# A change to a kernel

A Trainium2 kernel in raw Bass. Each change is traced through the code before it is run; then its result is given, and at the end why.

## The inputs

From the reference program:

~~~python
kernel_name = 'mk_recurrent_d1_jaxref_r2_0768df'
_drawn_inputs = setup_inputs
def setup_inputs(seed: int=0):
    np.random.seed(seed)
    _w = jnp.asarray
    def _L0_attn_setup():
        import jax, jax.numpy as jnp
        import numpy as np
        B, T, D, R = (8, 1024, 1024, 4)
        key = jax.random.key(seed)
        ks = jax.random.split(key, 9)
        u = jax.random.normal(ks[0], (B, T, D), dtype=jnp.float32)
        a = 3.0 + 0.2 * jax.random.uniform(ks[1], (D,), dtype=jnp.float32)
        b = 0.02 * jax.random.normal(ks[2], (D,), dtype=jnp.float32)
        c = 0.02 * jax.random.normal(ks[3], (D,), dtype=jnp.float32)
        d = 0.02 * jax.random.normal(ks[4], (D,), dtype=jnp.float32)
        gate_w = jax.random.normal(ks[5], (D, D), dtype=jnp.float32) / np.float32(np.sqrt(D))
        gate_b = jnp.zeros((D,), dtype=jnp.float32)
        d_lr_u = 0.02 * jax.random.normal(ks[6], (D, R), dtype=jnp.float32)
        d_lr_v = 0.02 * jax.random.normal(ks[7], (R, D), dtype=jnp.float32)
        return {'u': u, 'a': a, 'b': b, 'c': c, 'd': d, 'gate_w': gate_w, 'gate_b': gate_b, 'd_lr_u': d_lr_u, 'd_lr_v': d_lr_v}
    _L0_attn_in = _L0_attn_setup()
    def _L0_ffn_setup():
        import jax, jax.numpy as jnp
        import numpy as np
        TOP_K = 2
        key = jax.random.key(seed)
        ks = jax.random.split(key, 5)
        B, S, D, INTER, E = (4, 1024, 1024, 1024, 8)
        x = jax.random.normal(ks[0], (B, S, D), dtype=jnp.float32)
        w1 = jax.random.normal(ks[1], (INTER, D), dtype=jnp.float32) * (1.0 / np.sqrt(D))
        w3 = jax.random.normal(ks[2], (INTER, INTER), dtype=jnp.float32) * (1.0 / np.sqrt(INTER))
        w2 = jax.random.normal(ks[3], (D, INTER), dtype=jnp.float32) * (1.0 / np.sqrt(INTER))
        wr = jax.random.normal(ks[4], (E, D), dtype=jnp.float32) * (1.0 / np.sqrt(D))
        return {'x': x, 'w1': w1, 'w3': w3, 'w2': w2, 'wr': wr}
    _L0_ffn_in = _L0_ffn_setup()
    _d = {'L0_attn_u': _L0_attn_in['u'], 'L0_attn_a': _L0_attn_in['a'], 'L0_attn_b': _L0_attn_in['b'], 'L0_attn_c': _L0_attn_in['c'], 'L0_attn_d': _L0_attn_in['d'], 'L0_attn_gate_w': _L0_attn_in['gate_w'], 'L0_attn_gate_b': _L0_attn_in['gate_b'], 'L0_attn_d_lr_u': _L0_attn_in['d_lr_u'], 'L0_attn_d_lr_v': _L0_attn_in['d_lr_v'], 'L0_ffn_w1': _L0_ffn_in['w1'], 'L0_ffn_w3': _L0_ffn_in['w3'], 'L0_ffn_w2': _L0_ffn_in['w2'], 'L0_ffn_wr': _L0_ffn_in['wr']}
    _x0 = _d['L0_attn_u']
    _d['L0_attn_u'] = jax.random.normal(jax.random.fold_in(jax.random.key(seed), 1), (4, 1024, 1024), dtype=_x0.dtype)
    del _x0
    return _d
def setup_inputs(seed=0):
    import zlib
    import numpy as np
    out = dict(_drawn_inputs(seed))
    spreads = {'L0_attn_gate_b': (0.0, 0.8)}
    factors = {'L0_attn_a': 8.0,
     'L0_attn_b': 8.0,
     'L0_attn_c': 8.0,
     'L0_attn_gate_w': 4.385,
     'L0_attn_d_lr_u': 8.0,
     'L0_attn_d_lr_v': 8.0,
     'L0_ffn_w1': 7.842,
     'L0_ffn_w3': 2.955,
     'L0_ffn_wr': 8.0}
    for name, (base, spread) in spreads.items():
        noise = np.random.default_rng([zlib.crc32(name.encode()), seed]).standard_normal(out[name].shape)
        drawn = base * np.exp(spread * noise) if base else spread * noise
        out[name] = jnp.asarray(drawn.astype(out[name].dtype))
    for name, factor in factors.items():
        out[name] = (out[name] * factor).astype(out[name].dtype)
    return out
~~~

## The kernel

This version passes the check below. Parts that the changes do not touch are left out, as marked.

~~~python
from contextlib import ExitStack
import concourse.bass as bass
from concourse import mybir
P = 128
D = 1024
KT = D // P
TOK = 4096
SEQ = 1024
UT = 1024
HT = 512
E = 8
RANK = 4
EPS = 1e-5
Q = 32
NQ = P // Q
QC = D // NQ
NU = 4
GATE = 4
# ... lines 19 to 21 left out
RAW = 2
SOURCE = {L2: 2, L2 + 1: 3, L2 + 2: 0, L2 + 3: 1}
FOLDED = tuple(n for n in SOURCE if SOURCE[n] < RAW)
JOBS = [(u, r) for u in (2, 3, 0, 1) for r in range(KT)] + [("wr", 0)]
JOBS += [("w1", r) for r in range(KT)]
PLACES = 9
BANKS = 5
# ... lines 29 to 34 stand in the diff
CA, CB, CC, CD, CG, CU, CV, CW, CN = 0, 8, 16, 24, 32, 40, 72, 104, 360
CHAINS = ((0, 1), (2,), (3, 4), (5, 6))
# ... lines 37 to 39 left out
BLK = {"a": (0, 0), "c": (1, 0), "b": (0, 1), "d": (1, 1)}
# ... lines 41 to 69 left out
        self.eng = eng
        self.seen = {}
    def wait_ge(self, sem, value):
        if value > self.seen.get(id(sem), 0):
            self.seen[id(sem)] = value
            self.eng.wait_ge(sem, value)
def counts(*names):
    return {name: k + 1 for k, name in enumerate(names)}
# ... lines 78 to 97 left out
HI = counts(*((0, i) for i in (2, 4, 5, 6)), *((n, i) for n in range(1, NN) for i in range(7)))
LO = HI
TS = counts(*((0, k) for k in (2, 4, 1)), *((n, k) for n in range(1, NN) for k in (1, 2, 4, 3)))
SS = counts(*((0, k) for k in (1, 2, 4)), *((w, k) for w in (1, 2) for k in (1, 3, 2, 4)))
WH = counts(*((0, p) for p in (4, 2, 5, 6)), *((1, p) for p in range(5)), (2, 0), (1, 5), (2, 1), (1, 6),
            *((2, p) for p in range(2, 7)))
WO = counts(*((0, p) for p in (2, 4, 5, 6)), *((w, p) for w in (1, 2) for p in range(7)))
# ... lines 105 to 110 stand in the diff
BACK = (counts(*range(RAW, GATE)), counts(*range(RAW, GATE), *((n, h) for n in FOLDED for h in range(2))))
PIECES = {"a": 4, "c": 2}
PART = counts(*((b, k) for b in "ac" for k in range(PIECES[b])))
HALVES = (slice(0, 2), slice(2, 4))
def program(nc, x, xT, xa, wB, w11, w1, wr, w2T, small, out):
    loads, loaded = {}, [0] * PLACES
    for n in range(NN):
        for b in "acbd" if n else "bd":
# ... lines 119 to 125 left out
    for n in range(NN):
        for c, chain in enumerate(chains(n)):
            for j in range(4):
                b = (4 * (4 * n + c + (n > 0)) + j) % BANKS
                for i in chain:
                    bank[(n, i, j)] = b
                    before_in_bank[(n, i, j)] = held[b]
# ... lines 133 to 138 stand in the diff
    pr_d = nc.dram_tensor("pr_d", (P, RANK), F32).ap()
    with ExitStack() as ctx:
        def sb(name, shape, dt=F32):
            return ctx.enter_context(nc.sbuf_tensor(name, shape, dt))
        def ps(name, shape):
            return ctx.enter_context(nc.psum_tensor(name, shape, F32))
        def sem(name):
            return ctx.enter_context(nc.semaphore(name))
        def both(name):
            with nc.sbuf_tensor(name + "f", [P, 4, HT], F32) as f:
                pass
# ... lines 150 to 156 stand in the diff
                with nc.sbuf_tensor("tail", [P, 4, HT], F32) as tail:
                    pass
            X.append(both(f"x{q}"))
        s1 = sb("s1", [P, 4, HT])
        u3 = sb("u3", [P, 4, HT])
        rows = sb("rows", [P, 2, D])
        bcs = [sb(f"bc{h}", [P, 2, HT]) for h in range(2)]
        cst = sb("cst", [P, CN])
        L = sb("L", [P, TOK // P, E])
        lg = sb("lg", [P, KT * Q])
        mhalf = sb("mhalf", [P, 4])
        iota = sb("iota", [P, E])
        mvu = sb("mvu", [P, 2 * NU, Q])
        nm = sb("nm", [P, 1])
        acs = sb("acs", [P, 2 * NU, 2, 4])
        ws = sb("ws", [P, KT])
        wrs = sb("wrs", [P, 1])
        sw = sb("sw", [P, E])
        hb = sb("hb", [P, KT])
        aa = sb("aa", [P, KT])
# ... lines 177 to 182 stand in the diff
        y = sb("y", [P, KT, Q])
        mvs = sb("mvs", [P, Q])
        def w_f(p, part):
            return W[p][part][0][:, :, :]
        def w_r(p, part):
            return W[p][part][1][:, :, :]
        def w_from(w, p):
            return {0: w_f(2, 1), 1: w_f(6, 1), 2: w_f(6, 0)}.get(p, w_f(p, 1)) if w == 0 else w_f(p, 1)
        def piece(buf, c0, m, n):
            return buf[:, c0:c0 + m * n].rearrange("p (m n) -> p m n", n=n)
        Pz = bcs[0][:, :, :].rearrange("p a n -> p (a n)").rearrange("p (t q) -> p t q", q=Q)
# ... lines 194 to 204 left out
        wr32 = cst[:, CW:CW + KT * Q].rearrange("p (k e) -> p k e", e=Q)
# ... lines 206 to 211 left out
        lgp = [ps(f"lgp{i}", [P, HT]) for i in range(2)]
# ... lines 213 to 217 left out
        s_cst = sem("s_cst")
        s_po = sem("s_po")
        s_pz = sem("s_pz")
        s_xs = [sem(f"s_xs{b}") for b in "acbd"]
# ... lines 222 to 234 left out
        s_td = sem("s_td")
        s_hq = sem("s_hq")
# ... lines 237 to 242 stand in the diff
        s_s = sem("s_s")
        s_sws = sem("s_sws")
# ... lines 245 to 247 left out
        s_mm = sem("s_mm")
# ... lines 249 to 258 left out
        s_lq = sem("s_lq")
        s_rt = sem("s_rt")
# ... lines 261 to 297 left out
        def xf(n, name):
            return X[PLACE[n][name][0]][0][:, :, :]
        def xr(n, name):
            return X[PLACE[n][name][0]][1][:, :, :]
        def in_group(v, q):
            return v.rearrange("p (j q i) -> p q j i", q=NQ, i=Q)[:, q, :, :]
        def done(g):
            return 4 * (g + 1)
        def vacated(on, n, name):
# ... lines 307 to 313 left out
            elif was == "T1":
                on.wait_ge(s_t, TS[(0, 1)])
                on.wait_ge(s_lq, LQ[(0, "b")])
# ... lines 317 to 319 left out
            else:
                on.wait_ge(s_mm, done(was))
        def raw_in(on, n, b):
            if n == 0 and b in "ac":
                for s in s_x0[b]:
                    on.wait_ge(s, 16)
            elif RAW <= n < GATE:
                on.wait_ge(s_ln, LN[(n, b)])
            elif n in FOLDED:
                on.wait_ge(s_fs, FOLD[(n, b)])
            else:
                loaded_in(on, n, b)
# ... lines 332 to 336 left out
        def w_in(on, w, i):
# ... lines 338 to 342 left out
            else:
                on.wait_ge(s_wo, WO[(w, i)])
        def part_in(on, b, k):
            on.wait_ge(s_xo0, PART[(b, k)])
# ... lines 347 to 352 stand in the diff
            return 8 * n + 4 * i + j + 1
        def sl(n, i, j):
            return 12 * (n - RAW) + 4 * (i - 4) + j + 1
        def c_buf(n, i, j):
            if i == 1 and n >= L2:
                return xf(n, "p")[:, j, :]
# ... lines 359 to 362 left out
            return xf(n, "o")[:, j, :] if n < L2 else xt[:, j, :]
# ... lines 364 to 415 left out
        def _(eng):
            on = Waits(eng)
            def row(q):
                if q >= 2:
                    job_done(on, q - 2)
                of, r = JOBS[q]
# ... lines 422 to 428 left out
                eng.dma_start(job_buf(q)[0:E, :] if of == "wr" else job_buf(q), src).then_inc(s_row[q % 2], 16)
            def sums_out():
                job_done(on, JOBS.index(("wr", 0)))
                eng.dma_start(sw_d, wrs[0:E, :]).then_inc(s_sws, 16)
# ... lines 433 to 435 left out
            def first_block(b, k):
                src = xa[k] if b == "a" else part(xT[BATCH[0], 1, 0], b, k)
                eng.dma_start(part(xf(0, b), b, k), src).then_inc(s_x0[b][k], 16)
            def first_weights(b, k):
                eng.dma_start(part(w_from(0, 1), b, k), part(wB[0, 0, 1], b, k)).then_inc(s_w0[b][k], 16)
            def weights(w, p, o, k):
                if w:
                    on.wait_ge(s_mm, done(7 * ((GATE, L2)[w - 1] - 1) + p))
                eng.dma_start(w_f(p, 1), wB[w, o - 1, k - 1]).then_inc(s_wl[p], 16)
            def load(n, b):
                kh, h = BLK[b]
# ... lines 447 to 449 left out
                elif n == GATE:
                    on.wait_ge(s_xs["acbd".index(b)], 16)
# ... lines 452 to 457 left out
                eng.dma_start(xf(n, b), src).then_inc(s_pl[loads[(n, b)][0]], 16)
            def save(b):
                raw_in(on, RAW, b)
                kh, h = BLK[b]
                eng.dma_start(xh_d[kh, h], xf(RAW, b)).then_inc(s_xs["acbd".index(b)], 16)
            def stats_out(s):
                on.wait_ge(s_mvs, MV[s])
                to = mv_d[s].rearrange("r (t q i) -> q (r t) i", q=NQ, i=Q)
                for q in range(NQ):
                    eng.dma_start(to[q], mvs[Q * q:Q * q + 8, :]).then_inc(s_mvd, 16)
            def stats_back(n, h):
                s = 2 * n + h if n < GATE else 2 * SOURCE[n] + h
                on.wait_ge(s_mvd, 16 * NQ * MV[s])
# ... lines 471 to 488 left out
            def keep_back(k):
                n, i = KEPT[k]
                o, h = OUT_OF[i]
                on.wait_ge(s_mm, done(HOME[k][3]))
# ... lines 493 to 498 stand in the diff
            def parts_back():
                on.wait_ge(s_ps, 16)
                eng.dma_start(bcs[1][:, 1, :], pr_d.rearrange("p r -> (p r)").partition_broadcast(P)).then_inc(s_at, 16)
            def copy(s):
                r0, r1 = max(E, s * P), (s + 1) * P
# ... lines 504 to 512 left out
            eng.dma_start(cst[:, :], small).then_inc(s_cst, 16)
# ... lines 514 to 516 left out
            for t in range(4, len(TILES)):
# ... lines 518 to 568 left out
                        row(q)
                if (n, p, j) in turned_at:
# ... lines 571 to 576 stand in the diff
                    sums_back()
                if (n, p, j) in save_at:
# ... lines 579 to 583 left out
                if n == NN - 1:
                    if at == (4, 0):
# ... lines 586 to 588 left out
                        for q in range(NQ):
                            eng.dma_start(x8[rows8[q], :], x[0:E, q * QC:(q + 1) * QC]).then_inc(s_x8, 16)
                    if at == (2, 0):
                        on.wait_ge(s_mm, done(7 * (NN - 1) + 1))
# ... lines 593 to 595 left out
                    if at == (4, 1):
                        on.wait_ge(s_oz, 1)
                        on.wait_ge(s_yt, 1)
                        for q in range(NQ):
                            for g in range(NQ):
                                eng.dma_start(y8[rows8[q], :].rearrange("e (k c) -> e k c", c=P)[:, :, Q * g:Q * (g + 1)],
# ... lines 602 to 605 left out
            for q in range(NQ - 1):
                eng.dma_start(out[0:E, q * QC:(q + 1) * QC], fin[rows8[q], :]).then_inc(s_out, 16)
            on.wait_ge(s_cp, 16 * (TOK // P))
            on.wait_ge(s_out, 16 * NQ)
        @block.gpsimd
        def _(eng):
            on = Waits(eng)
            eng.memset(mhalf[:, :], -0.5).then_inc(s_po, 1)
# ... lines 614 to 619 stand in the diff
                ins.then_inc(s_po, 1)
                on.wait_ge(s_po, count[0])
            def deviations(s):
                job_done(on, 4 * MV[s] - 1)
                eng.tensor_scalar(mvu[:, s, 0:4], acs[:, s, 0, :], 1.0 / D, None, ALU.mult)
                link(eng.tensor_scalar(mvu[:, s, 4:8], acs[:, s, 1, :], 1.0 / D, EPS, ALU.mult, ALU.add))
# ... lines 626 to 630 left out
            eng.memset(y[:, :, E:Q], 0.0).then_inc(s_y, 1)
            on.wait_ge(s_mm, done(TAIL_AFTER))
            eng.memset(tb[:, 0:D + QC], 0.0).then_inc(s_oz, 1)
        @block.scalar
        def _(eng):
            on = Waits(eng)
            count = [0]
            def link(ins):
                count[0] += 1
                ins.then_inc(s_ac, 1)
                on.wait_ge(s_ac, count[0])
# ... lines 642 to 645 left out
            def row_sums(q):
                job_loaded(on, q)
                of, r = JOBS[q]
                buf = job_buf(q)
                if of == "w1":
                    eng.activation(buf, buf, ACT.Copy, accum_out=ws[:, r:r + 1]).then_inc(s_st2, 1)
                    return
                if of == "wr":
                    eng.activation(buf[0:E, :], buf[0:E, :], ACT.Copy, accum_out=wrs[0:E, :]).then_inc(s_st2, 1)
# ... lines 655 to 659 left out
            def first_block(b, k):
                on.wait_ge(s_x0[b][k], 16)
                eng.activation(part(xr(0, "h" + "01"[b == "c"]), b, k), part(xf(0, b), b, k), ACT.Copy).then_inc(s_xh0, 1)
            def first_weights(b, k):
                p = "ac".index(b)
                on.wait_ge(s_w0[b][k], 16)
                if (b, k) == ("a", 0):
                    eng.activation(w_r(0, 0)[:, 0, 2 * P:HT], w_from(0, 0)[:, 0, 2 * P:HT], ACT.Copy).then_inc(s_wh0, 1)
                    return
                eng.activation(part(w_r(p, 0), b, k), part(w_from(0, p), b, k), ACT.Copy).then_inc(s_wh0, 1)
            def high3(e):
                vacated(on, 0, "h3")
# ... lines 672 to 677 stand in the diff
                eng.activation(w_r(3, 0)[:, of, :], w_f(3, 1)[:, of, :], ACT.Copy).then_inc(s_wq, 1)
            def activated(n, b):
                on.wait_ge(s_fd, FOLD[(n, b)])
                eng.activation(xf(n, b), xf(n, b), ACT.Silu, scale=-1.0).then_inc(s_fs, 1)
            def high(n, i):
                vacated(on, n, f"h{i}")
                if i in (0, 1, 6):
                    raw_in(on, n, x_from(n, i))
                else:
                    on.wait_ge(s_t, TS[(n, {2: 2, 3: 3, 4: 4, 5: 1}[i])])
                eng.activation(xr(n, f"h{i}"), xf(n, x_from(n, i)), ACT.Copy).then_inc(s_hi, 1)
            def weights(w, p):
# ... lines 690 to 693 left out
                if (w, p) == (0, 6):
                    on.wait_ge(s_wo, WO[(0, 2)])
                eng.activation(w_r(p, 0), w_from(w, p), ACT.Copy).then_inc(s_wh, 1)
            def evict(n, i, j):
                bk = main[bank[(n, i, j)]][:, :]
                if i == 0:
                    on.wait_ge(s_mm, mm(n, i, j))
                    if n:
                        c_gone(on, n - 1, 6, j)
                    eng.activation(s1[:, j, :], bk, ACT.Copy).then_inc(s_pa, 1)
                elif (n, i) == (0, 3):
                    on.wait_ge(s_mm, mm(n, i, j))
                    c_gone(on, 0, 1, j)
                    eng.activation(u3[:, j, :], bk, ACT.Copy).then_inc(s_p3, 1)
                elif i == 1:
                    on.wait_ge(s_mm, mm(n, i, j))
# ... lines 710 to 713 left out
                    if n == GATE:
                        on.wait_ge(s_hb, 1)
                        eng.activation(c_buf(n, i, j), bk, ACT.Tanh, bias=hb[:, j:j + 1], scale=0.5).then_inc(s_pa, 1)
                    elif n < RAW:
                        eng.activation(c_buf(n, i, j), bk, ACT.Copy).then_inc(s_pa, 1)
                    else:
                        eng.activation(c_buf(n, i, j), bk, ACT.Silu).then_inc(s_pa, 1)
                elif i in OUT_OF and n >= RAW:
                    on.wait_ge(s_pv, pv(n, i, j))
                    c, o = c_buf(n, i, j), OUT_OF[i][0]
                    if n == GATE:
                        on.wait_ge(s_hb, 1)
                        eng.activation(c, c, ACT.Tanh, bias=hb[:, 4 * o + j:4 * o + j + 1], scale=0.5).then_inc(s_sl, 1)
# ... lines 727 to 751 left out
            for t in range(4, len(TILES)):
# ... lines 753 to 757 left out
                if n == 0:
# ... lines 759 to 774 left out
                    if at == (6, 2):
                        high(1, 1)
# ... lines 777 to 782 stand in the diff
                    if at == (0, 0):
                        activated(n, "b")
# ... lines 785 to 788 left out
                if at == (0, 0) and n == GATE:
                    on.wait_ge(s_cst, 16)
                    eng.activation(hb[:, :], cst[:, CG:CG + KT], ACT.Copy, scale=0.5).then_inc(s_hb, 1)
                    eng.activation(aa[:, :], cst[:, CA:CA + KT], ACT.Tanh).then_inc(s_hb, 1)
                if at == (1, 0) and n == GATE:
                    on.wait_ge(s_dl, 1)
                    eng.activation(th, dl, ACT.Tanh, scale=0.5).then_inc(s_th, 1)
# ... lines 796 to 838 left out
            eng.dma_start(out[0:E, q * QC:(q + 1) * QC], fin[rows8[q], :]).then_inc(s_out, 16)
        @block.tensor
        def _(eng):
# ... lines 842 to 850 left out
            def first_product(k):
                xh, xl = xr(0, "h0"), xr(0, "l0")
                wh, wl = w_r(0, 0), w_r(0, 1)
                out_of = [main[bank[(0, 0, j)]][:, :] for j in range(4)]
                js = [slice(j * P, (j + 1) * P) for j in range(4)]
                if k == 3:
                    part_in(on, "a", k)
                    for j in range(4):
                        three(out_of[j], wh[:, k, js[j]], wl[:, k, js[j]], xh[:, k, :], xl[:, k, :], False,
                              False).then_inc(s_mm, 1)
# ... lines 861 to 877 left out
            def second_product(k):
                xh, xl = xr(0, "h1"), xr(0, "l1")
                wh, wl = w_r(1, 0), w_r(1, 1)
                part_in(on, "c", k * PIECES["c"] // 4)
                for j in range(4):
                    bank_free(on, 0, 1, j)
                    js = slice(j * P, (j + 1) * P)
                    ins = three(main[bank[(0, 1, j)]][:, :], wh[:, k, js], wl[:, k, js], xh[:, k, :], xl[:, k, :],
                                False, k == 3)
                    if k == 3:
                        ins.then_inc(s_mm, 1)
            def product(n, i, j):
# ... lines 890 to 893 left out
                    w_in(on, w, i)
                    x_in(on, n, i)
# ... lines 896 to 901 stand in the diff
                        on.wait_ge(s_wz, k // 2 + 1)
                        on.wait_ge(s_lz, k // 2 + 1)
                    first, last = begins and k == 0, ends and k == 3
                    if n < L2:
                        ins = three(o, wh[:, k, js], wl[:, k, js], xh[:, k, :], xl[:, k, :], first, last)
                    else:
                        ins = three(o, xh[:, k, js], xl[:, k, js], wh[:, k, :], wl[:, k, :], first, last)
                ins.then_inc(s_mm, 1)
            def logits(n, b):
                kh, h = BLK[b]
                on.wait_ge(s_cst, 16)
                raw_in(on, n, b)
                if n and kh == 0:
                    on.wait_ge(s_rt, 2 * n + h - 1)
                for k in range(4):
                    for q in range(NQ):
# ... lines 918 to 923 stand in the diff
                on.wait_ge(s_pz, 2)
                on.wait_ge(s_rt, 2 * NU)
# ... lines 926 to 928 left out
                for j in of:
# ... lines 930 to 934 left out
                    for q in range(NQ):
                        ins = eng.matmul(acc[o][Q * q:Q * (q + 1), 0:P].rearrange("p (k i) -> p k i", i=Q),
# ... lines 937 to 939 left out
            def last_product(o, e):
# ... lines 941 to 944 left out
                for k in range(4 * o, 4 * o + 4):
                    for q in range(NQ):
                        r = q * QC + P * e
                        ins = eng.matmul(made8[e][Q * q:Q * (q + 1), :], tb[:, Q * k:Q * (k + 1)], w2f[:, k, r:r + P],
                                         start=(k == 4), stop=(k == 3))
                return ins
# ... lines 951 to 955 left out
            for t in range(7, len(TILES)):
# ... lines 957 to 959 left out
                    product(*tile_of(t))
                if n == 0:
# ... lines 962 to 970 stand in the diff
                aggregate(NN - 1, i, range(4)).then_inc(s_ph, 1)
            for e in range(2):
# ... lines 973 to 976 left out
        def _(eng):
            on = Waits(eng)
            count = [0]
            def link(ins):
                count[0] += 1
                ins.then_inc(s_dv, 1)
                on.wait_ge(s_dv, count[0])
            def tt(o, a, b, op):
                return eng.tensor_tensor(o, a, b, op)
            def stats_turned(s):
                on.wait_ge(s_mv, MV[s])
                on.wait_ge(s_po, 3)
                if MV[s] > 1:
                    on.wait_ge(s_mvd, 16 * NQ * (MV[s] - 1))
                eng.transpose(mvs[:, :], mvu[:, s, :]).then_inc(s_mvs, 1)
            def first_block(b, k):
# ... lines 993 to 997 left out
                tt(part(xr(0, "l" + h), b, k), part(xf(0, b), b, k), part(xr(0, "h" + h), b, k).bitcast(F32),
                   ALU.subtract).then_inc(s_xo0, 1)
            def first_weights(b, k):
# ... lines 1001 to 1004 left out
                tt(part(w_r(p, 1), b, k), part(w_from(0, p), b, k), part(w_r(p, 0), b, k).bitcast(F32),
                   ALU.subtract).then_inc(s_wo0, 1)
            def difference(e):
                for b in "bd":
                    raw_in(on, 0, b)
                of = HALVES[e]
                tt(xf(0, "f")[:, of, :], xf(0, "d")[:, of, :], xf(0, "b")[:, of, :], ALU.subtract).then_inc(s_td, 1)
            def low3(e):
                on.wait_ge(s_hq, e + 1)
                vacated(on, 0, "l3")
                of = HALVES[e]
                tt(xr(0, "l3")[:, of, :], xf(0, "f")[:, of, :], xr(0, "h3")[:, of, :].bitcast(F32),
                   ALU.subtract).then_inc(s_lz, 1)
            def weights_difference(e):
# ... lines 1019 to 1021 left out
                of = HALVES[e]
                tt(w_f(3, 1)[:, of, :], w_f(2, 1)[:, of, :], w_f(5, 1)[:, of, :], ALU.subtract).then_inc(s_sd, 1)
            def low_weights3(e):
                on.wait_ge(s_wq, e + 1)
                of = HALVES[e]
                tt(w_r(3, 1)[:, of, :], w_f(3, 1)[:, of, :], w_r(3, 0)[:, of, :].bitcast(F32), ALU.subtract).then_inc(s_wz, 1)
            def normalize(n, b):
                h = BLK[b][1]
                loaded_in(on, n, b)
                on.wait_ge(s_bc[h], 16 * BACK[h][n])
# ... lines 1032 to 1037 stand in the diff
                loaded_in(on, n, b)
                on.wait_ge(s_bc[1], 16 * BACK[1][(n, h)])
                job_done(on, len(JOBS) - 1)
                mean, rstd = bcs[1][:, 0, :], bcs[1][:, 1, :].unsqueeze(1).to_broadcast([P, 4, HT])
                for j in range(4):
                    o = 4 * kh + j
                    ins = eng.scalar_tensor_tensor(v[:, j, :], mean, ws[:, o:o + 1], v[:, j, :], ALU.mult, ALU.subtract)
                link(ins)
                tt(v, v, rstd, ALU.mult).then_inc(s_fd, 1)
            def low(n, i):
                on.wait_ge(s_hi, HI[(n, i)])
                if i < 2:
                    vacated(on, n, f"l{i}")
                    raw_in(on, n, x_from(n, i))
# ... lines 1052 to 1054 left out
                elif i != 6:
                    on.wait_ge(s_t, TS[(n, {2: 4, 3: 3, 4: 4, 5: 1}[i])])
# ... lines 1057 to 1063 stand in the diff
            def x_sum(n, k):
                a, b, c, d = (xf(n, q) for q in "abcd")
                f = xf(n, "f")
                aside = 1 < n < GATE
                if (n, k) == (0, 2):
                    raw_in(on, 0, "a")
                    on.wait_ge(s_hq, 2)
                    on.wait_ge(s_lz, 2)
                    tt(f, f, a, ALU.add).then_inc(s_t, 1)
                elif k == 1:
                    raw_in(on, n, "a")
                    raw_in(on, n, "b")
# ... lines 1076 to 1079 left out
                        on.wait_ge(s_lo, LO[(n, 0)])
                    else:
# ... lines 1082 to 1088 stand in the diff
                        vacated(on, n, "f")
                    raw_in(on, n, "d")
                    on.wait_ge(s_t, TS[(n, 1)])
# ... lines 1092 to 1098 stand in the diff
                elif k == 3:
# ... lines 1100 to 1106 stand in the diff
                else:
                    raw_in(on, n, "c")
# ... lines 1109 to 1112 left out
                    else:
                        on.wait_ge(s_xo0, PART[("c", 1)])
# ... lines 1115 to 1121 stand in the diff
                    return w_f(p, 1)
                if k == 1:
                    if w == 0:
                        on.wait_ge(s_sd, 2)
                        on.wait_ge(s_wl[4], wloads[(0, 4)])
                        tt(lo_of(5), lo_of(5), lo_of(4), ALU.add).then_inc(s_s, 1)
                    else:
                        for p in (3, 4):
                            on.wait_ge(s_wl[p], wloads[(w, p)])
                        on.wait_ge(s_mm, done(7 * ((GATE, L2)[w - 1] - 1) + 5))
                        tt(lo_of(5), lo_of(3), lo_of(4), ALU.add).then_inc(s_s, 1)
                elif k == 3:
                    on.wait_ge(s_wl[2], wloads[(w, 2)])
                    on.wait_ge(s_s, SS[(w, 1)])
                    tt(lo_of(3), lo_of(2), lo_of(3), ALU.subtract).then_inc(s_s, 1)
                elif k == 2:
# ... lines 1138 to 1140 left out
                    tt(w_from(w, 2), lo_of(5), lo_of(2), ALU.subtract).then_inc(s_s, 1)
                else:
# ... lines 1143 to 1147 left out
                    tt(lo_of(6), lo_of(6), w_from(w, 2), ALU.subtract).then_inc(s_s, 1)
            def low_weights(w, p):
# ... lines 1150 to 1156 left out
                tt(w_r(p, 1), w_from(w, p), w_r(p, 0).bitcast(F32), ALU.subtract).then_inc(s_wo, 1)
            def evict(n, i, j):
# ... lines 1159 to 1161 left out
                on.wait_ge(s_mm, mm(n, i, j))
# ... lines 1163 to 1188 left out
                tt(dst, old, bk, ALU.add).then_inc(s_pv, 1)
            def upper(j):
                on.wait_ge(s_p3, j + 1)
                on.wait_ge(s_pv, pv(0, 2, j))
                tt(u3[:, j, :], u3[:, j, :], s1[:, j, :], ALU.add).then_inc(s_pv, 1)
            def gated(i, j):
# ... lines 1195 to 1200 left out
                first8 = (u3 if i == 1 else xf(GATE, "o"))[:, :, 0:E]
                ins = eng.scalar_tensor_tensor(buf, buf, 1.0, xt[:, k % 4, :], ALU.add, ALU.mult,
                                               accum_out=us[:, h, e:e + 1])
                if h == 0 and j == 3:
                    link(ins)
                    ins = eng.tensor_scalar(ug8[:, 4 * o:4 * o + 4, :], first8, 0.5, None, ALU.mult)
                ins.then_inc(s_gx, 1)
            def logits_turned(c):
# ... lines 1209 to 1216 stand in the diff
                on.wait_ge(s_mv, len(MV))
                for s in range(2 * RAW):
                    of = L[:, 4 * s:4 * s + 4, :]
                    mean, rstd = (mvu[:, s, 4 * e:4 * e + 4].unsqueeze(2).to_broadcast([P, 4, E]) for e in range(2))
                    part_ = piece(lg[:, 0:P], 32 * s, 4, E)
                    link(tt(part_, mean, sw[:, :].unsqueeze(1).to_broadcast([P, 4, E]), ALU.mult))
                    link(tt(of, of, part_, ALU.subtract))
                    link(tt(of, of, rstd, ALU.mult))
            def each(v):
                return v.unsqueeze(2).to_broadcast([P, TOK // P, E])
            def two_greatest():
                on.wait_ge(s_rt, 2 * NU)
                on.wait_ge(s_ln, LN[(GATE - 1, "d")])
                number = iota[:, :].unsqueeze(1).to_broadcast([P, TOK // P, E])
                of = L[:, :, :]
                for r in range(2):
# ... lines 1233 to 1237 left out
                    if r == 0:
                        link(eng.scalar_tensor_tensor(rest, chosen[0], -3.0e38, of, ALU.mult, ALU.add))
                        of = rest
                tt(dl, top[:, 0, :], top[:, 1, :], ALU.subtract).then_inc(s_dl, 1)
            def shares():
# ... lines 1243 to 1248 left out
                tt(Pz[:, :, 0:E], chosen[0], chosen[1], ALU.add).then_inc(s_pz, 1)
            def mean_of_gated():
                on.wait_ge(s_cst, 16)
# ... lines 1252 to 1256 left out
                eng.tensor_reduce(prs[:, :], pr[:, :, :].rearrange("p k r -> p r k"), AX.X, ALU.add).then_inc(s_um, 1)
# ... lines 1258 to 1291 left out
            eng.tensor_copy(part(xr(0, "h0"), "a", 0), part(xf(0, "a"), "a", 0)).then_inc(s_xd, 1)
            on.wait_ge(s_w0["a"][0], 16)
            for q in range(2):
                of = slice(q * P, (q + 1) * P)
                eng.tensor_copy(w_r(0, 0)[:, 0, of], w_from(0, 0)[:, 0, of]).then_inc(s_wc, 1)
# ... lines 1297 to 1311 left out
            for t in range(4, len(TILES)):
# ... lines 1313 to 1357 left out
                if n == L2 and at in ((0, 0), (0, 1)):
                    gated(6, 2 + j)
# ... lines 1360 to 1366 stand in the diff
                if n in FOLDED and at == (0, 0):
                    fold(n, "d")
                if n > L2 and at == (0, 1):
                    low(n, 1)
                if at == (0, 1):
# ... lines 1372 to 1382 stand in the diff
                if at == ((2, 1) if n < L2 else (2, 3)):
                    low(n, 4)
# ... lines 1385 to 1395 left out
                if RAW <= m < GATE:
                    if at == (3, 3):
# ... lines 1398 to 1404 stand in the diff
                if m <= L2 and at == (6, 1):
                    low(m, 1)
# ... lines 1407 to 1436 left out
                if n == L2:
                    if at == (1, 2):
# ... lines 1439 to 1444 stand in the diff
            on.wait_ge(s_x8, 16 * NQ)
            on.wait_ge(s_ye, 16 * NQ * NQ)
            for e in range(2):
                of = slice(e * P, (e + 1) * P)
                on.wait_ge(s_fe, e + 1)
                link(tt(fin[:, of], gate8[:, of], y8[:, of], ALU.mult))
                tt(fin[:, of], fin[:, of], x8[:, of], ALU.add).then_inc(s_fin, 1)
# ... lines 1452 to 1480 left out
~~~

## The check

Each version is built for the chip and then run in the instruction-level simulator with its race detector on. The run must end, and the outputs must be finite and agree with the reference within bounds. A version can fail by a data race, a semaphore race, a deadlock, NaN or inf, wrong values, a read of memory that it has not written, or a refusal by the build. The simulator fills memory that was never written with NaN and refuses most reads of bytes that still belong to an earlier tile.

## Change 1, to the kernel above

~~~diff
--- before.py
+++ after.py
@@ -29,6 +29,8 @@
 F32 = mybir.dt.float32
 F32R = mybir.dt.float32r
 U32 = mybir.dt.uint32
+F16 = mybir.dt.float16
+BF16 = mybir.dt.bfloat16
 ALU = mybir.AluOpType
 ACT = mybir.ActivationFunctionType
 AX = mybir.AxisListType
@@ -105,6 +107,9 @@
 LN = counts(*((n, b) for n in range(RAW, GATE) for b in "acbd"))
 LQ = counts(*((n, b) for n in range(GATE) for b in "acbd"))
 FOLD = counts(*((n, b) for n in FOLDED for b in "acbd"))
+SHIFT = 1024.0
+SPLIT = counts(*((n, b) for n in range(RAW, GATE) for b in "acbd"))
+SPLIT_AT = {"a": (5, 0), "c": (5, 1), "b": (6, 0), "d": (6, 1)}
 PH = counts(*((NN - 1, i) for i in (4, 5, 1, 6)))
 GX = counts(*((i, j) for i in OUT_OF for j in range(4)))
 MV = counts(*(2 * u + h for u in (2, 3, 0, 1) for h in range(2)))
@@ -133,6 +138,7 @@
                     held[b] = (n, i, j)
     xh_d = nc.dram_tensor("xh_d", (2, 2, P, 4, HT), F32).ap()
     H_d = nc.dram_tensor("H_d", (NU, 2, 2, P, 4, HT), F32).ap()
+    V_d = nc.dram_tensor("V_d", (2, 2, P, 4, HT), F32).ap()
     G_d = nc.dram_tensor("G_d", (NU - 1, 2, 2, P, 4, HT), F32).ap()
     sw_d = nc.dram_tensor("sw_d", (E, 1), F32).ap()
     mv_d = nc.dram_tensor("mv_d", (2 * NU, 2, HT), F32).ap()
@@ -150,7 +156,16 @@
             return f, sb(name + "r", [P, 4, HT], F32R)
         with nc.sbuf_tensor("w2f", [P, KT, D], F32) as w2f:
             pass
-        W = [(both(f"wh{p}"), both(f"wl{p}")) for p in range(7)]
+        W, halves = [], {}
+        for p in range(7):
+            parts = []
+            for e in range(2):
+                for b in SPLIT_AT:
+                    if SPLIT_AT[b] == (p, e):
+                        with nc.sbuf_tensor(f"split{b}", [P, 2, 4, HT], F16) as halves[b]:
+                            pass
+                parts.append(both("wh wl".split()[e] + str(p)))
+            W.append(parts)
         X = []
         for q in range(PLACES):
             if q == TAIL:
@@ -177,6 +192,8 @@
         us = sb("us", [P, 2, KT])
         um = sb("um", [P, KT])
         prs = sb("prs", [P, RANK])
+        wrb = sb("wrb", [P, KT, Q], BF16)
+        wrest = sb("wrest", [P, KT, E])
         rr = sb("rr", [P, RANK])
         de = sb("de", [P, KT])
         ug8 = sb("ug8", [P, KT, E])
@@ -237,6 +254,12 @@
         s_lz = sem("s_lz")
         s_sd = sem("s_sd")
         s_wq = sem("s_wq")
+        s_c16 = sem("s_c16")
+        s_l16 = sem("s_l16")
+        s_zb = sem("s_zb")
+        s_wb = sem("s_wb")
+        s_vs = sem("s_vs")
+        s_vl = [sem(f"s_vl{p}") for p in range(2)]
         s_wz = sem("s_wz")
         s_wh = sem("s_wh")
         s_wo = sem("s_wo")
@@ -347,6 +370,14 @@
             on.wait_ge(s_wo0, PART[(b, k)])
         def mm(n, i, j):
             return 4 * rank(n, i) + j + 1
+        def split_free(on, n, b):
+            on.wait_ge(s_mm, done(7 * (n - 1) + SPLIT_AT[b][0]))
+            on.wait_ge(s_vs, 64)
+        def read_raw(on, n, b):
+            if n < RAW:
+                on.wait_ge(s_lq, LQ[(n, b)])
+            else:
+                on.wait_ge(s_l16, SPLIT[(n, b)])
         def pv(n, i, j):
             return 20 * n + 4 * (i - 2) + j + 1
         def pa(n, i, j):
@@ -493,6 +524,14 @@
                 for j in range(4):
                     c_gone(on, n, i, j)
                 eng.dma_start(kept(k), G_d[n - L2, o, h]).then_inc(s_gl[k], 16)
+            def keep_weights(k):
+                on.wait_ge(s_wo, WO[(0, 5 + k)])
+                for e in range(2):
+                    eng.dma_start(V_d[k, e], w_f(5 + k, e)).then_inc(s_vs, 16)
+            def weights_back(n, k):
+                on.wait_ge(s_lq, LQ[(n, "d")])
+                for e in range(2):
+                    eng.dma_start(w_f(5 + k, e), V_d[k, e]).then_inc(s_vl[k], 16)
             def parts_out():
                 on.wait_ge(s_um, 1)
                 eng.dma_start(pr_d, prs[:, :]).then_inc(s_ps, 16)
@@ -571,6 +610,10 @@
                     stats_out(turned_at[(n, p, j)])
                 if (n, p, j) in back_at:
                     stats_back(*back_at[(n, p, j)])
+                if n == 1 and at in ((0, 2), (1, 0)):
+                    keep_weights(at[0])
+                if RAW <= n < GATE and at in ((2, 2), (2, 3)):
+                    weights_back(n, at[1] - 2)
                 if n == GATE - 1 and at == (2, 0):
                     sums_out()
                 if n == GATE - 1 and at == (3, 0):
@@ -614,6 +657,7 @@
             eng.iota(iota[:, :], pattern=[[-1, E]], base=E, channel_multiplier=0,
                      allow_small_or_imprecise_dtypes=True).then_inc(s_po, 1)
             eng.memset(mvu[:, :, 8:Q], 0.0).then_inc(s_po, 1)
+            eng.memset(wrb[:, :, :], 0.0).then_inc(s_zb, 1)
             count = [3]
             def link(ins):
                 count[0] += 1
@@ -672,6 +716,10 @@
                 on.wait_ge(s_td, e + 1)
                 of = HALVES[e]
                 eng.activation(xr(0, "h3")[:, of, :], xf(0, "f")[:, of, :], ACT.Copy).then_inc(s_hq, 1)
+            def split_high(n, b):
+                split_free(on, n, b)
+                raw_in(on, n, b)
+                eng.activation(halves[b][:, 0, :, :], xf(n, b), ACT.Copy, scale=SHIFT).then_inc(s_c16, 1)
             def weights3(e):
                 on.wait_ge(s_sd, e + 1)
                 of = HALVES[e]
@@ -777,6 +825,16 @@
                     if (n, p, j) in job_at:
                         row_sums(job_at[(n, p, j)])
                     continue
+                if RAW <= m < GATE:
+                    if at == (6, 1):
+                        split_high(m, "a")
+                    if at == (6, 2):
+                        split_high(m, "c")
+                if RAW <= n < GATE:
+                    if at == (0, 1):
+                        split_high(n, "b")
+                    if at == (1, 0):
+                        split_high(n, "d")
                 if n > L2 and at == (0, 0):
                     high(n, 1)
                 if n in FOLDED:
@@ -896,6 +954,8 @@
                 xh, xl = xr(n, f"h{i}"), xr(n, lo_place(n, i))
                 wh, wl = w_r(i, 0), w_r(i, 1)
                 js = slice(j * P, (j + 1) * P)
+                if RAW <= n < GATE and i > 4:
+                    on.wait_ge(s_vl[i - 5], 32 * (n - RAW + 1))
                 begins, ends = (i in [c[e] for c in chains(n)] for e in (0, -1))
                 for k in range(4):
                     if (n, i) == (0, 3):
@@ -918,6 +978,19 @@
                         ins = eng.matmul(lgp[h][Q * q:Q * (q + 1), 0:P].rearrange("p (j i) -> p j i", i=Q),
                                          wr32[:, 4 * kh + k, :], in_group(xf(n, b)[:, k, :], q),
                                          start=(kh == 0 and k == 0), stop=(kh == 1 and k == 3))
+                ins.then_inc(s_lq, 1)
+            def logits_split(n, b):
+                kh, h = BLK[b]
+                on.wait_ge(s_wb, 1)
+                on.wait_ge(s_l16, SPLIT[(n, b)])
+                if kh == 0:
+                    on.wait_ge(s_rt, 2 * n + h - 1)
+                for k in range(4):
+                    for e in range(2):
+                        for q in range(NQ):
+                            ins = eng.matmul(lgp[h][Q * q:Q * (q + 1), 0:P].rearrange("p (j i) -> p j i", i=Q),
+                                             wrb[:, 4 * kh + k, :], in_group(halves[b][:, e, k, :], q),
+                                             start=(kh == 0 and k == 0 and e == 0), stop=(kh == 1 and k == 3 and e == 1))
                 ins.then_inc(s_lq, 1)
             def aggregate(n, i, of):
                 o, h = OUT_OF[i]
@@ -962,9 +1035,12 @@
                     if at == (1, 3):
                         for b in "acbd":
                             logits(0, b)
-                if n in (1, 2, 3) and at == (0, 3):
+                if n == 1 and at == (0, 3):
                     for b in "acbd":
                         logits(n, b)
+                if RAW <= n < GATE and at == (2, 1):
+                    for b in "acbd":
+                        logits_split(n, b)
             for n, i in KEPT:
                 aggregate(n, i, range(4))
             for i in (4, 5, 1, 6):
@@ -1032,6 +1108,22 @@
                 mean, rstd = (bcs[h][:, r, :].unsqueeze(1).to_broadcast([P, 4, HT]) for r in range(2))
                 link(tt(xf(n, b), xf(n, b), mean, ALU.subtract))
                 tt(xf(n, b), xf(n, b), rstd, ALU.mult).then_inc(s_ln, 1)
+            def split_low(n, b):
+                on.wait_ge(s_c16, SPLIT[(n, b)])
+                eng.scalar_tensor_tensor(halves[b][:, 1, :, :], xf(n, b), SHIFT, halves[b][:, 0, :, :], ALU.mult,
+                                         ALU.subtract).then_inc(s_l16, 1)
+            def router_split():
+                on.wait_ge(s_cst, 16)
+                on.wait_ge(s_zb, 1)
+                link(eng.tensor_scalar(wrest[:, :, :], wr32[:, :, 0:E], 1.0 / SHIFT, None, ALU.mult))
+                for e in range(3):
+                    of = wrb[:, :, E * e:E * (e + 1)]
+                    ins = eng.tensor_copy(of, wrest[:, :, :])
+                    if e == 2:
+                        ins.then_inc(s_wb, 1)
+                        return
+                    link(ins)
+                    link(tt(wrest[:, :, :], wrest[:, :, :], of, ALU.subtract))
             def fold(n, b):
                 kh, h = BLK[b]
                 v = xf(n, b)
@@ -1057,7 +1149,7 @@
                 else:
                     raw_in(on, n, "d")
                     if n < GATE:
-                        on.wait_ge(s_lq, LQ[(n, "d")])
+                        read_raw(on, n, "d")
                     if n == RAW:
                         on.wait_ge(s_xs[3], 16)
                 tt(xr(n, lo_place(n, i)), xf(n, x_from(n, i)), xr(n, f"h{i}").bitcast(F32), ALU.subtract).then_inc(s_lo, 1)
@@ -1082,7 +1174,7 @@
                         on.wait_ge(s_xo0, PART[("a", 3)])
                         on.wait_ge(s_t, TS[(0, 2)])
                     if n < GATE and not aside:
-                        on.wait_ge(s_lq, LQ[(n, "a")])
+                        read_raw(on, n, "a")
                     tt(f if aside else a, b, a, ALU.subtract).then_inc(s_t, 1)
                 elif k == 2:
                     if not aside:
@@ -1092,7 +1184,7 @@
                     if aside:
                         on.wait_ge(s_hi, HI[(n, 0)])
                         on.wait_ge(s_lo, LO[(n, 0)])
-                        on.wait_ge(s_lq, LQ[(n, "a")])
+                        read_raw(on, n, "a")
                     if n == RAW:
                         on.wait_ge(s_xs[0], 16)
                     tt(a if aside else f, d, f if aside else a, ALU.subtract).then_inc(s_t, 1)
@@ -1100,7 +1192,7 @@
                     raw_in(on, n, "d")
                     on.wait_ge(s_t, TS[(n, 1)])
                     if n < GATE:
-                        on.wait_ge(s_lq, LQ[(n, "b")])
+                        read_raw(on, n, "b")
                     if n == RAW:
                         on.wait_ge(s_xs[2], 16)
                     tt(b, d, b, ALU.subtract).then_inc(s_t, 1)
@@ -1115,7 +1207,7 @@
                     if n == RAW:
                         on.wait_ge(s_xs[1], 16)
                     if n < GATE:
-                        on.wait_ge(s_lq, LQ[(n, "c")])
+                        read_raw(on, n, "c")
                     tt(c, c, a if aside else f, ALU.subtract).then_inc(s_t, 1)
             def w_sum(w, k):
                 def lo_of(p):
@@ -1209,8 +1301,13 @@
                 on.wait_ge(s_lq, 2 * (c + 1))
                 on.wait_ge(s_rt, c)
                 flat = lg[:, 0:P]
+                of = flat.rearrange("p (j e) -> p j e", e=Q)
                 link(eng.transpose(flat, lgp[c % 2][:, 0:P]))
-                eng.tensor_copy(L[:, 4 * c:4 * c + 4, :], flat.rearrange("p (j e) -> p j e", e=Q)[:, :, 0:E]).then_inc(s_rt, 1)
+                if c < 2 * RAW:
+                    eng.tensor_copy(L[:, 4 * c:4 * c + 4, :], of[:, :, 0:E]).then_inc(s_rt, 1)
+                    return
+                link(tt(of[:, :, E:2 * E], of[:, :, E:2 * E], of[:, :, 2 * E:3 * E], ALU.add))
+                tt(L[:, 4 * c:4 * c + 4, :], of[:, :, 0:E], of[:, :, E:2 * E], ALU.add).then_inc(s_rt, 1)
             def logits_normalized():
                 on.wait_ge(s_rt, 2 * NU)
                 on.wait_ge(s_swl, 16)
@@ -1360,7 +1457,7 @@
                 if n == GATE - 1 and at == (4, 1):
                     logits_normalized()
                 if n in (1, 2, 3):
-                    if at == (1, 3):
+                    if at == ((2, 2) if n >= RAW else (1, 3)):
                         logits_turned(2 * n)
                     if at == (3, 0):
                         logits_turned(2 * n + 1)
@@ -1372,11 +1469,14 @@
                     x_sum(n, 1)
                 if RAW <= n < GATE and at == (0, 2):
                     normalize(n, "d")
+                    split_low(n, "b")
                 if at == (0, 3):
                     x_sum(n, 2)
                     x_sum(n, 4)
                 if at == (1, 1):
                     low(n, 2)
+                    if RAW <= n < GATE:
+                        split_low(n, "d")
                     x_sum(n, 3)
                 if at == ((1, 3) if n < L2 else (2, 1)):
                     low(n, 3)
@@ -1398,7 +1498,10 @@
                         normalize(m, "a")
                     if at == (4, 2):
                         normalize(m, "c")
+                    if at == (6, 2):
+                        split_low(m, "a")
                     if at == (6, 3):
+                        split_low(m, "c")
                         normalize(m, "b")
                 if m < NN and at == ((5, 3) if m in FOLDED else (5, 2)):
                     low(m, 0)
@@ -1439,6 +1542,8 @@
                         mean_of_gated()
                 if n == L2 + 1 and at == (1, 1):
                     attention()
+                if n == 1 and at == (2, 2):
+                    router_split()
             evict(NN - 1, 6, 3)
             aggregate_turned(1)
             aggregate_turned(0)
~~~

### Trace

**Step 1, hunks in order.**
1. `F16`, `BF16` names.
2. `SHIFT = 1024.0`; `SPLIT`, counted a, c, b, d for n = 2, 3; `SPLIT_AT`, giving weight places (5,0), (5,1), (6,0), (6,1).
3. `V_d` in DRAM, four 8 KiB-per-partition blocks.
4. `halves[b]`, F16 `[P, 2, 4, HT]`, opened and closed just before `both("wh5")` and its three successors.
5. `wrb` bf16 `[P, 8, 32]`, `wrest` `[P, 8, 8]`.
6. Seven semaphores.
7. `split_free`, `read_raw`.
8. Sync queue: `keep_weights`, `weights_back`, with calls.
9. GpSimd: a memset of `wrb`.
10. ScalarE: `split_high`, with calls.
11. TensorE: a wait on `s_vl`; `logits_split` at (2,1) for n = 2, 3.
12. VectorE: `split_low`, `router_split`, `read_raw` in place of `s_lq` waits, a new `logits_turned`, with calls.

**Step 2, aliasing and space.** Does `halves[b]` cover exactly one weight tile? It is 2*4*512*2 = 8192 bytes; `both` gives 4*512*4 = 8192. Each is released by its `with` before the lasting tensor is taken, the same scheme that `both` uses for its f view. So "a" is wh5, "c" wl5, "b" wh6, "d" wl6.

Space: W 14*8192 = 114688, X 9*8192 = 73728, `s1`+`u3` 16384, `rows` 8192, `bcs` 8192, together 221184. Small tensors printed: cst 1440, L 1024, lg 1024, mhalf 16, iota 32, mvu 1024, nm 4, acs 256, ws 32, wrs 4, sw 32, hb 32, aa 32, us 64, um 32, prs 16, rr 16, de 32, ug8 256, y 1024, mvs 128, together 6520. New: 512 + 256 = 768. The sum is 228472. The Trainium skill's SBUF page gives 224 KiB active, 229376, leaving at most 904 bytes before any DMA scratch is taken off. Padding to 32 bytes would take about 104. Lines 194 to 204 are left out and might allocate; the names shown there are views where visible. The printed total fits.

**Step 3, saving the weights.** `keep_weights(k)` at n = 1 waits `WO[(0, 5 + k)]`. Low weights are written by VectorE after the high ones, so both halves are final. Four DMAs give `s_vs` = 64, and only the full sum 64 is awaited, so mixed completions cannot mislead it. They only read while products of n = 1 read. `at` is used on the next printed line, so it exists.

**Step 4, overwriting.** For n = 2, "a": `done(7 * 1 + 5)` = 4*13 = 52, the end of product (1,5); "b" and "d" wait `done(13)` = 56. With `s_vs` ≥ 64 ScalarE then writes half 0. `split_low` waits `s_c16` ≥ `SPLIT`, so VectorE's half 1 comes after the same two conditions. Call order on ScalarE: (6,1) a, (6,2) c, (0,1) b, (1,0) d. On VectorE: (6,2) a, (6,3) c, (0,2) b, (1,1) d. Both agree with a, c, b, d; counts 1..4 for n = 2 and 5..8 for n = 3.

Is `m` known on ScalarE? Its lines 753 to 757 are left out; VectorE uses `m` as the following group. No printed line decides it there.

**Step 5, reading the raw values.** `raw_in` gives `LN[(n, b)]`. Normalization: a at (3,3), c at (4,2), b at (6,3), d at (0,2). ScalarE (6,1) needs a, (6,2) needs c, (0,1) needs b, (1,0) needs d: each earlier on VectorE. VectorE (6,2) needs ScalarE (6,1), (6,3) needs (6,2), (0,2) needs (0,1), (1,1) needs (1,0). Every arrow points back, so no cycle here.

Who overwrites the raw tiles? n = 2 and 3 are `aside`, so `x_sum` k = 1 writes f. k = 2 at (0,3) writes a after `read_raw(on, n, "a")`, reached at (6,2). k = 4 writes c at (0,3), with c reached at (6,3). k = 3 writes b at (1,1), where `split_low(n, "d")` stands before it and b was done at (0,2). `low(n, 6)` waits for d; its call site is left out, and must follow (1,1). `s_l16` follows `s_c16`, so ScalarE's read is covered too. TensorE no longer reads these raw tiles for logits.

**Step 6, logits.** `logits_split` runs after tile (2,1). It needs `s_l16` at d, from VectorE (1,1), and `s_wb`, from n = 1 (2,2). For n = 2: `s_rt` ≥ 3 for h = 0, from `logits_turned(2)` at n = 1 (1,3); ≥ 4 for h = 1, from (3,0). For n = 3: 5 and 6, from n = 2 (2,2) and (3,0). VectorE's `logits_turned(2 * n)` moved to (2,2), after TensorE (2,1); had it stayed at (1,3) VectorE would have stalled before its later work. It waits 2*(4+1) = 10 for c = 4, which is a and c of n = 2.

Start is raised once per quadrant (k = 0, e = 0) with output `Q * q`, and stop at the last. Groups in different quadrants of a bank are independent by the Trainium skill's PSUM page. h = 0 and h = 1 use separate 2 KiB tensors, so turning one while the other fills does not collide.

**Step 7, restoring.** `weights_back` waits `LQ[(n, "d")]` = 12 for n = 2, 16 for n = 3, so TensorE's reads of `halves` ended; VectorE's and ScalarE's came before. Each k adds 32 to `s_vl[k]`; products i = 5, 6 wait 32*(n - 1) = 32, then 64. The second pair is issued only after product (2,5) and (2,6) met 32 (via `split_free` for n = 3), so no ambiguity. `V_d` reads follow `s_vs` ≥ 64 through ScalarE, VectorE, TensorE. At n = 4 the new weights wait `done(7 * 3 + p)`, after the restored reads. Sync blocks at (2,2) on TensorE (2,1), which needs nothing printed from later Sync work.

The bytes return through `w_f`, F32, and are read through `w_r`, F32R: same bits, already rounded when saved.

**Step 8, values.** A normalized row of 1024 has magnitude at most 32, so times 1024 at most 32768, below fp16's largest. The two halves carry about 22 bits; small residues stay above fp16's smallest step after the shift. Weights over 1024 split into three bf16 parts, about 24 bits. Columns 0:8, 8:16, 16:24 hold the parts, 24:32 are the memset's zero, ordered by `s_zb`. After the 32x32 transpose `of` has e = 32 with the same columns; second plus third, then plus first, gives the logit. The scale cancels.

**Step 9, operands.** The matmul takes a bf16 stationary and an fp16 moving operand. They are loaded by separate instructions; the Trainium skill does not say that two different 16-bit types are refused. The fp16 outputs have no accumulator. `router_split` links each write to its next read, and its last copy raises `s_wb`.

**Step 10, weighing.** No printed line yields a race, cycle or wrong number. What stays open is the mixed-type matmul, the address-level treatment of F32R bytes restored by DMA, the hidden call of `low(n, 6)`, and small space. The riskiest new access is the reuse of wh5 to wl6 as `halves`; it is closed by `split_free` on one side and `on.wait_ge(s_vl[i - 5], 32 * (n - RAW + 1))` on the other. The forecast is a pass, with a build refusal as the likeliest alternative.

Verdict before the run: it passes the check (chance of passing: 77 in 100).

### Result

The version read memory that it had not written, or went out of bounds.

~~~text
RuntimeError: Attempt to read data for sbuf tensor wh5f (id: 28) accessed memory that's potentially conflicting with
  - wh5r (line 148, 
~~~

## Why change 1 failed

Another version passed the same check. Against the failing version:

~~~diff
--- before.py
+++ after.py
@@ -527,11 +527,11 @@
             def keep_weights(k):
                 on.wait_ge(s_wo, WO[(0, 5 + k)])
                 for e in range(2):
-                    eng.dma_start(V_d[k, e], w_f(5 + k, e)).then_inc(s_vs, 16)
+                    eng.dma_start(V_d[k, e], w_r(5 + k, e).bitcast(F32)).then_inc(s_vs, 16)
             def weights_back(n, k):
                 on.wait_ge(s_lq, LQ[(n, "d")])
                 for e in range(2):
-                    eng.dma_start(w_f(5 + k, e), V_d[k, e]).then_inc(s_vl[k], 16)
+                    eng.dma_start(w_r(5 + k, e).bitcast(F32), V_d[k, e]).then_inc(s_vl[k], 16)
             def parts_out():
                 on.wait_ge(s_um, 1)
                 eng.dma_start(pr_d, prs[:, :]).then_inc(s_ps, 16)
~~~

The message names a read of `wh5f` whose bytes potentially conflict with `wh5r`. `both` gives each place two names for one 8192-byte block: it takes the F32 view, closes it, then takes the lasting F32R tensor, and `w_f` returns the first, `w_r` the second.

The last writers before the save use the second name: `weights` does `eng.activation(w_r(p, 0), ...)` and `low_weights` writes `w_r(p, 1)`. `keep_weights(0)` then issues `eng.dma_start(V_d[k, e], w_f(5 + k, e))`. For `k` = 0, `e` = 0 that reads `wh5f` while the bytes belong to `wh5r`, which is the refusal. The message prints no instruction, but this is the only printed read of `wh5f`: `weights_back` only writes it, and `w_from` never returns `w_f(5, 0)`.

The rule is in the section on the check, and the message applies it: most reads of bytes still belonging to an earlier tile are refused. Order and data were not at fault; `on.wait_ge(s_wo, WO[(0, 5 + k)])` stands before the read.

In the repair, `w_r(5 + k, e).bitcast(F32)` in `keep_weights` reads under the owner's name. The matching line in `weights_back` restores under the name that `product` reads; without it a second refusal is likely (not run). Address and bytes stay the same, so the repair satisfies the check by naming the owner. The result shows only the checker objecting.

The trace in hindsight. Step 7 went wrong: "The bytes return through `w_f`, F32, and are read through `w_r`, F32R: same bits". It argued from bits, while the check goes by the tile that owns the bytes. It also looked only at the restore. Step 3 took the save as sound because "both halves are final", without asking under which name they were written, although step 2 had noted that the F32 view is released first. Step 10 listed the F32R bytes as open but only for the restore. It also called the reuse of wh5 to wl6 as `halves` the riskiest new access, when the access that failed was the save's read by `w_f`.

The printed code showed it. `low_weights` reads its high half as `w_r(p, 0).bitcast(F32)`, and `first_block` and `low3` do likewise with `xr(...)`: tiles written as F32R are read as F32 by a bitcast of that name. `w_f` is read where a load or sum wrote it by `w_f`. `keep_weights` broke that pattern.

Step 2's space count was not at fault: it allowed about 104 bytes for padding, named the lines left out, and the passing version has the same allocations.

To carry over. Where two tensors share bytes under different names, check for each new DMA read or save that it uses the name of the last writer (or a bitcast of it), and for each restore that it uses the name that the next reader uses (or a bitcast of it), besides checking the order.
